# A change to a kernel

A Trainium2 kernel in Tile. Each change is traced through the code before it is run; then its result is given, and at the end why.

## The inputs

From the reference program:

~~~python
kernel_name = 'mk_prb_d2_jaxref_r8_40acb0'
~~~

The reference program's inputs, by name, type and shape:

~~~text
L0_attn_x: float32 [4, 512, 128]
L0_attn_W_disp: float32 [128, 256]
L0_attn_W_val: float32 [128, 128]
L0_attn_rel_pos_emb: float32 [64, 16]
L0_attn_W_strain: float32 [16, 16]
L0_attn_W_pos: float32 [16, 16]
L0_attn_W_bond: float32 [16, 1]
L0_attn_W_dmg: float32 [16, 16]
L0_attn_b_dmg: float32 [16]
L0_attn_W_dmg_out: float32 [16, 1]
L0_attn_b_dmg_out: float32 [1]
L0_attn_W_cproj: float32 [128, 128]
L0_ffn_scale: float32 [128]
L0_ffn_gate_w: float32 [16, 128]
L0_ffn_gate_b: float32 [16]
L0_ffn_mlp1_w: float32 [16, 256, 128]
L0_ffn_mlp1_b: float32 [16, 256]
L0_ffn_mlp2_w: float32 [16, 128, 128]
L0_ffn_mlp2_b: float32 [16, 128]
L1_attn_w_qkv: float32 [128, 384]
L1_attn_w_out: float32 [128, 128]
L1_ffn_rw1: float32 [128, 512]
L1_ffn_rb1: float32 [512]
L1_ffn_rw2: float32 [512, 8]
L1_ffn_rb2: float32 [8]
L1_ffn_W1: float32 [8, 128, 512]
L1_ffn_b1: float32 [8, 512]
L1_ffn_W2: float32 [8, 512, 128]
L1_ffn_b2: float32 [8, 128]
~~~

## The kernel

This version passes the check below. Parts that the changes do not touch are left out, as marked.

~~~python
import math
from contextlib import ExitStack
import concourse.bass as bass
import concourse.tile as tile
from concourse import mybir
from concourse._compat import with_exitstack
FP = mybir.dt.float32
I32 = mybir.dt.int32
AF = mybir.ActivationFunctionType
ALU = mybir.AluOpType
AX = mybir.AxisListType
PSUM = bass.MemoryType.PSUM
P = 128
B, T, C = 4, 512, 128
NT = B * T // P
TPB = T // P
H = 16
BD = 16
WIN = 64
PADW = T + 4
BW = 192
E0, K0 = 16, 4
E1, K1 = 8, 2
F1 = 512
NS = 2 * TPB
NB = (NS * P * K1 + E1 * (P - 1)) // P
WX = 2 * F1 + 4 + C
LIMIT = 7.0
ALPHA = 1.702
EPS = 1e-5
MASKED = -1.0e30
CONST_COLS = {
    "ident": 128, "hmask": 8, "mask8": 8, "lt16": 256, "lt8": 64, "ones8": 1, "rep": 128,
    "upper": 128, "full": NB, "count": NB, "own": 1, "token": NS, "along": 128,
}
def const_offsets():
    at, offs = 0, {}
    for name, n in CONST_COLS.items():
        offs[name] = (at, at + n)
        at += n
    return offs, at
def shape_constants():
# ... lines 43 to 46 left out
    parts = {
# ... lines 48 to 53 left out
        "rep": (p[:, None] == m[None, :] % BD),
        "upper": p[:, None] < m[None, :],
        "full": np.broadcast_to(P * np.arange(NB)[None], (P, NB)),
        "count": np.broadcast_to(np.arange(NB)[None], (P, NB)),
        "own": p[:, None],
        "token": p[:, None] + P * np.arange(NS)[None, :],
        "along": np.broadcast_to(m[None, :], (P, P)),
    }
    return np.concatenate(
        [np.asarray(parts[k], np.float32).reshape(P, -1) for k in CONST_COLS], axis=1
    )
def woven(*tracks):
    live = [[g, n, 0] for g, n in tracks]
    while live:
        t = min(live, key=lambda v: (v[2] + 1) / v[1])
        t[2] += 1
        if next(t[0], "end") == "end" or t[2] == t[1]:
            live.remove(t)
        yield
def weave(*tracks):
    for _ in woven(*tracks):
        pass
@with_exitstack
def two_layers(ctx: ExitStack, tc: tile.TileContext, w: dict, consts: bass.AP, out: bass.AP):
    nc = tc.nc
    keep = ctx.enter_context(tc.tile_pool(name="keep", bufs=1))
    small = ctx.enter_context(tc.tile_pool(name="small", bufs=2))
    ps_acc = ctx.enter_context(tc.tile_pool(name="ps_acc", bufs=1, space=PSUM))
    ps_f = ctx.enter_context(tc.tile_pool(name="ps_f", bufs=2, space=PSUM))
    dram = ctx.enter_context(tc.tile_pool(name="dram", bufs=1, space=bass.MemoryType.DRAM))
    def bank():
        return ps_f.tile([P, 512], FP, tag="f", name="bank")
    def accbank():
        return ps_acc.tile([P, 512], FP, tag="acc", name="accbank")
    x1 = keep.tile([P, NT, C], FP, name="x1")
    x_in = w["L0_attn_x"].rearrange("b (t p) c -> p b t c", p=P)
    def load_row(b):
        nc.sync.dma_start(out=x1[:, b * TPB:(b + 1) * TPB, :], in_=x_in[:, b])
    load_row(0)
    offs, ncols = const_offsets()
    cst = keep.tile([P, ncols], FP, name="cst")
    nc.scalar.dma_start(out=cst, in_=consts)
    def c_(name):
        return cst[:, offs[name][0]:offs[name][1]]
    ident = c_("ident")
    w_disp = keep.tile([C, H * BD], FP, name="w_disp")
    nc.scalar.dma_start(out=w_disp, in_=w["L0_attn_W_disp"])
    bonds = keep.tile([BD, 35], FP, name="bonds")
# ... lines 102 to 106 left out
    b_out = keep.tile([P, 1], FP, name="b_out")
    nc.sync.dma_start(out=b_out, in_=w["L0_attn_b_dmg_out"].partition_broadcast(P))
    w_pos = keep.tile([BD, BD], FP, name="w_pos")
    nc.sync.dma_start(out=w_pos, in_=w["L0_attn_W_pos"])
    rel = keep.tile([WIN, BD], FP, name="rel")
    nc.sync.dma_start(out=rel, in_=w["L0_attn_rel_pos_emb"])
    rows = keep.tile([5, 128], FP, name="rows")
    nc.sync.dma_start(out=rows[0:4, :], in_=w["L1_ffn_rb1"].rearrange("(c f) -> c f", f=128))
    nc.sync.dma_start(out=rows[4:5, :], in_=w["L0_ffn_scale"][None, :])
    gate_w = keep.tile([E0, C], FP, name="gate_w")
    nc.sync.dma_start(out=gate_w, in_=w["L0_ffn_gate_w"])
    b1_0 = keep.tile([E0, 256], FP, name="b1_0")
    nc.sync.dma_start(out=b1_0, in_=w["L0_ffn_mlp1_b"])
    gate_b = keep.tile([P, E0], FP, name="gate_b")
    nc.sync.dma_start(out=gate_b, in_=w["L0_ffn_gate_b"].partition_broadcast(P))
    w_val = keep.tile([C, C], FP, name="w_val")
    nc.sync.dma_start(out=w_val, in_=w["L0_attn_W_val"])
    b2_0 = keep.tile([E0, C], FP, name="b2_0")
# ... lines 125 to 127 left out
    w_cproj = keep.tile([C, C], FP, name="w_cproj")
    nc.sync.dma_start(out=w_cproj, in_=w["L0_attn_W_cproj"])
    rw2 = keep.tile([P, 4, E1], FP, name="rw2")
    nc.sync.dma_start(out=rw2, in_=w["L1_ffn_rw2"].rearrange("(c p) e -> p c e", p=P))
    rb2 = keep.tile([P, E1], FP, name="rb2")
    nc.sync.dma_start(out=rb2, in_=w["L1_ffn_rb2"].partition_broadcast(P))
    eps = keep.tile([P, 1], FP, name="eps")
    nc.vector.memset(eps, EPS)
    top = keep.tile([P, 1], FP, name="top")
# ... lines 137 to 139 left out
    brep = keep.tile([P, 35], FP, name="brep")
    nc.scalar.copy(brep, pst[:, 0:35])
    hmask = c_("hmask")
    blocks = keep.tile([P, 2, P], FP, name="blocks")
    place = keep.tile([P, 2, 35], FP, name="place")
# ... lines 145 to 154 left out
    w_posrep = keep.tile([BD, 8, BD], FP, name="w_posrep")
# ... lines 156 to 158 left out
    relT = keep.tile([BD, WIN], FP, name="relT")
# ... lines 160 to 162 left out
    posb = keep.tile([P, WIN], FP, name="posb")
    nc.scalar.copy(posb, pst[:, 0:WIN])
    def layernorm(b, dst, pin=False):
        mv = small.tile([P, TPB, 2], FP, tag="mv", name="mv")
        for i in range(TPB):
            st = small.tile([P, 6], FP, tag="st", name="st")
            ins = nc.vector.bn_stats(st, x1[:, b * TPB + i, :])
            if pin and not i:
                tc.keep_in_program_order(ins)
            nc.vector.bn_aggr(mv[:, i, :], st)
        rs = inv_sqrt(mv[:, :, 1], 1.0)
        for i in range(TPB):
            nc.vector.tensor_scalar(
                dst[:, i, :], x1[:, b * TPB + i, :], mv[:, i, 0:1], rs[:, i:i + 1],
                ALU.subtract, ALU.mult,
            )
    def inv_sqrt(src, scale):
        sd = small.tile([P, TPB], FP, tag="sd", name="sd")
        nc.scalar.activation(sd, src, AF.Sqrt, bias=eps, scale=scale)
        rs = small.tile([P, TPB], FP, tag="rs", name="rs")
        nc.vector.reciprocal(rs, sd)
        return rs
    def transposed(src):
        pt = bank()
        for i in range(TPB):
            nc.tensor.transpose(pt[:, i * P:(i + 1) * P], src[:, i, :], ident)
        return pt
    def routes(pool, tag, g, n, k, less, dst, picks=None):
        shape = [P, TPB, n, n]
        both = pool.tile([P, 2, TPB, n * n], FP, tag=tag, name="both")
        gt, eq = both[:, 0], both[:, 1]
        other = g[:, :, None, :].to_broadcast(shape)
        own = g[:, :, :, None].to_broadcast(shape)
        gt4 = gt.rearrange("p t (a b) -> p t a b", a=n)
        eq4 = eq.rearrange("p t (a b) -> p t a b", a=n)
        nc.vector.tensor_tensor(gt4, other, own, ALU.is_gt)
        nc.vector.tensor_tensor(eq4, other, own, ALU.is_equal)
        nc.vector.tensor_tensor(eq, eq, less[:, None, :].to_broadcast([P, TPB, n * n]), ALU.mult)
        nc.vector.tensor_tensor(gt, gt, eq, ALU.add)
        rank = small.tile([P, TPB, n], FP, tag=f"rank{n}", name="rank")
        nc.vector.tensor_reduce(rank, gt4, AX.X, ALU.add)
        rank, ranks = rank if picks is None else picks, rank
        nc.vector.tensor_scalar(rank, ranks, float(k), None, ALU.is_lt)
        mx = small.tile([P, TPB], FP, tag="rmx", name="rmx")
        nc.vector.tensor_reduce(mx, g, AX.X, ALU.max)
        nc.vector.tensor_tensor(dst, g, mx[:, :, None].to_broadcast([P, TPB, n]), ALU.subtract)
        nc.scalar.activation(dst, dst, AF.Exp)
        nc.vector.tensor_tensor(dst, dst, rank, ALU.mult)
        nc.vector.tensor_reduce(mx, dst, AX.X, ALU.add)
        nc.vector.reciprocal(mx, mx)
        nc.vector.tensor_tensor(dst, dst, mx[:, :, None].to_broadcast([P, TPB, n]), ALU.mult)
    def route_rows(pool, route, n, store, scale):
        pt = bank()
        for i in range(TPB):
            nc.tensor.transpose(pt[:n, i * P:(i + 1) * P], route[:, i, :], ident)
        rT = pool.tile([n, T], FP, tag=f"rT{n}", name="rT", bufs=1)
        nc.scalar.copy(rT, pt[:n, :])
        rs = rT
        if scale != 1.0:
            rs = pool.tile([n, T], FP, tag=f"rs{n}", name="rs", bufs=1)
            nc.scalar.mul(rs, pt[:n, :], scale)
        nc.sync.dma_start(out=store, in_=rs)
        return rT
    def rows_of(b):
        return x1[:, b * TPB:(b + 1) * TPB, :].rearrange("p t c -> p (t c)")
    def add_rows(b, py):
        nc.vector.tensor_tensor(rows_of(b), rows_of(b), py, ALU.add)
    chain = ctx.enter_context(tc.tile_pool(name="chain", bufs=2))
    wp = ctx.enter_context(tc.tile_pool(name="wp", bufs=2))
    xT = keep.tile([C, B * T], FP, name="xT")
    ROW = 8 * T
    by_t = dram.tile([P + 1, ROW], FP, name="by_t")
    by_s = dram.tile([T, H * BW], FP, name="by_s")
    wT_all = dram.tile([E0, P, 3 * P], FP, name="wT_all")
    route_d = [[dram.tile([n, T], FP, name=f"route{n}_{b}") for b in range(B)] for n in (E0,)]
    va = [keep.tile([P, H, 32], FP, name=f"va{i}") for i in range(2)]
# ... lines 239 to 241 left out
    def band_values(b, valn):
        o = chain.tile([P, TPB, C], FP, tag="o", name="o", bufs=1)
        for st in range(TPB):
            f = wp.tile([P, 8, P], FP, tag="f", name="f")
# ... lines 246 to 253 left out
            g = wp.tile([P, H, WIN], FP, tag="g", name="g", bufs=1)
# ... lines 255 to 268 left out
            for half in range(2):
                wb = wp.tile([P, 8, BW], FP, tag="w", name="wb")
# ... lines 271 to 297 left out
            avs = chain.tile([P, 4, P], FP, tag="avs", name="avs", bufs=1)
# ... lines 299 to 302 left out
            rd = small.tile([P, H, 1], FP, tag="rd0", name="rd")
# ... lines 304 to 309 left out
        pt = transposed(o)
        oT = chain.tile([C, T], FP, tag="avs", name="oT", bufs=1)
        nc.scalar.copy(oT, pt)
        yield
        py = bank()
# ... lines 315 to 319 left out
    def paced(mm):
        if pace:
            tc.add_manual_dep(
                mm.ins, pace[-1].ins.name,
                mybir.DependencyInfo(mybir.DependencyClass.NoSync, mybir.DependencyReason.DATA),
                reason="experts spread over the steps",
            )
    class Pairs:
        pass
    sets, part_of = {}, {}
    ones = keep.tile([P, P], FP, name="ones")
    nc.gpsimd.memset(ones, 1.0)
    xs_d = [dram.tile([NS * P, C], FP, name=f"xs{s}") for s in range(2)]
    ys_d = [dram.tile([NB * P, C], FP, name=f"ys{s}") for s in range(2)]
    def begin(b, pool, deep):
        if b not in part_of:
            made = sets[b // 2] = Pairs()
            made.gates = chain.tile([P, NS, E1], FP, tag="gates", name="gates")
            made.picks = chain.tile([P, NS, E1], FP, tag="picks", name="picks")
            part_of[b] = part_of[b + 1] = made
        own = slice(b % 2 * TPB, (b % 2 + 1) * TPB)
        xn = chain.tile([P, TPB, C], FP, tag="o", name="xn", bufs=1)
        rw1 = pool.tile([P, WX], FP, tag="wx", name="rw1", bufs=deep)[:, 0:F1]
        nc.sync.dma_start(out=rw1, in_=w["L1_ffn_rw1"])
        layernorm(b, xn)
        nc.sync.dma_start(
            out=xs_d[b // 2][b % 2 * T:(b % 2 + 1) * T, :].rearrange("(t p) c -> p t c", p=P), in_=xn
        )
        yield
        pt = transposed(xn)
        nc.scalar.copy(xT[:, b * T:(b + 1) * T], pt)
        yield
        hs = []
        for c in range(4):
            ph = bank()
            paced(nc.tensor.matmul(ph, rw1[:, c * P:(c + 1) * P], xT[:, b * T:(b + 1) * T], start=True, stop=True))
            h = chain.tile([P, T], FP, tag="h", name="h", bufs=4)
            nc.scalar.activation(h, ph, AF.Relu, bias=cols[:, c:c + 1])
            hs.append(h)
            if c % 2:
                yield
        pg = bank()
        for i in range(TPB):
            for c in range(4):
                nc.tensor.matmul(
                    pg[:, i * E1:(i + 1) * E1], hs[c][:, i * P:(i + 1) * P], rw2[:, c, :],
                    start=(c == 0), stop=(c == 3),
                )
        scores = small.tile([P, TPB, E1], FP, tag="scores1", name="scores1")
        nc.vector.tensor_tensor(
            scores, pg[:, :TPB * E1].rearrange("p (t e) -> p t e", e=E1),
            rb2[:, None, :].to_broadcast([P, TPB, E1]), ALU.add,
        )
        routes(
            small, "pairs", scores, E1, K1, c_("lt8"), part_of[b].gates[:, own, :], part_of[b].picks[:, own, :]
        )
        yield
    def pairs(s, pool, deep):
        m = sets[s]
        shape = [P, NS, E1]
        picks, gates = m.picks, m.gates
        pt = bank()
        flat = picks.rearrange("p t e -> p (t e)")
        nc.tensor.matmul(pt[:, 0:NS * E1], c_("upper"), flat, start=True, stop=True)
        nc.tensor.matmul(pt[:, NS * E1:2 * NS * E1], ones, flat, start=True, stop=True)
        inside = pt[:, 0:NS * E1].rearrange("p (t e) -> p t e", e=E1)
        pre = pool.tile([P, NS + 1, E1], FP, tag="pre", name="pre")
# ... lines 387 to 392 left out
        t64 = pool.tile([P, E1, NS], FP, tag="t64", name="t64")
# ... lines 394 to 396 left out
        blk = pool.tile([P, 3, E1], FP, tag="blk", name="blk")
        nc.vector.tensor_reduce(blk[:, 0, :], t64, AX.X, ALU.add)
        t8 = pool.tile([P, E1, E1], FP, tag="t8", name="t8")
# ... lines 400 to 404 left out
        off = pool.tile(shape, FP, tag="off", name="off")
# ... lines 406 to 411 left out
        two = pool.tile([P, 2, NS, E1], FP, tag="two", name="two")
        nc.vector.tensor_tensor(two[:, 0], off, picks, ALU.mult)
        nc.vector.scalar_tensor_tensor(two[:, 1], off, far, picks, ALU.subtract, ALU.mult)
        ends = pool.tile([P, 2, NS], FP, tag="ends", name="ends")
        nc.vector.tensor_reduce(ends[:, 0, :], two[:, 0], AX.X, ALU.max)
        nc.vector.tensor_reduce(ends[:, 1, :], two[:, 1], AX.X, ALU.min)
        at = pool.tile([P, 2, NS], FP, tag="at", name="at")
        place_ = pool.tile([P, 2, NS], I32, tag="place", name="place_")
# ... lines 420 to 425 left out
        at = at.rearrange("p k t -> p (k t)")
        n2 = 2 * NS
        wide = [P, n2, NB]
        tb = chain.tile([P, T], FP, tag="h", name="tb", bufs=4)[:, 0:n2 * NB].rearrange("p (n j) -> p n j", j=NB)
        in_blk = pool.tile([P, 2, n2], FP, tag="in_blk", name="in_blk")
        count = c_("count")[:, None, :].to_broadcast(wide)
        nc.vector.tensor_tensor(
            tb, at[:, :, None].to_broadcast(wide), c_("full")[:, None, :].to_broadcast(wide), ALU.is_ge
        )
        nc.vector.tensor_reduce(in_blk[:, 0, :], tb, AX.X, ALU.add)
        nc.vector.tensor_scalar(in_blk[:, 0, :], in_blk[:, 0, :], 1.0, None, ALU.subtract)
        nc.vector.scalar_tensor_tensor(in_blk[:, 1, :], in_blk[:, 0, :], -float(P), at, ALU.mult, ALU.add)
        nc.vector.tensor_tensor(tb, in_blk[:, 0, :, None].to_broadcast(wide), count, ALU.is_equal)
        nc.vector.tensor_tensor(
            tb.rearrange("p (k t) j -> p k t j", k=2), tb.rearrange("p (k t) j -> p k t j", k=2),
            c_("token")[:, None, :, None].to_broadcast([P, 2, NS, NB]), ALU.mult,
        )
        pt = bank()
        for t in range(n2):
            if not t % 4:
                sel = pool.tile([P, 4, P], FP, tag="sel", name="sel", bufs=2)
                nc.vector.tensor_tensor(
                    sel, in_blk[:, 1, t:t + 4, None].to_broadcast([P, 4, P]),
                    c_("along")[:, None, :].to_broadcast([P, 4, P]), ALU.is_equal,
                )
            nc.tensor.matmul(pt[:, 0:NB], sel[:, t % 4, :], tb[:, t, :], start=(t == 0), stop=(t == n2 - 1))
        whose = pool.tile([P, NB], I32, tag="whose", name="whose")
        nc.vector.tensor_copy(whose, pt[:, 0:NB])
        xs, ys = xs_d[s], ys_d[s]
        yield
        tj = chain.tile([P, T], FP, tag="h", name="tj", bufs=4)[:, 0:NB * E1].rearrange("p (j e) -> p j e", e=E1)
        nc.vector.tensor_tensor(
            tj, blk[:, 2:3, :].to_broadcast([P, NB, E1]), c_("count")[:, :, None].to_broadcast([P, NB, E1]), ALU.is_le
        )
        be = pool.tile([P, NB], FP, tag="be", name="be")
        nc.vector.tensor_reduce(be, tj, AX.X, ALU.add)
        nc.vector.tensor_scalar(be, be, float(P), float(P * (E1 - 1)), ALU.mult, ALU.min)
        which = pool.tile([P, NB], I32, tag="which", name="which")
        nc.vector.tensor_scalar(which, be, c_("own"), None, ALU.add)
        nc.vector.tensor_tensor(two, two, ends[:, :, :, None].to_broadcast([P, 2, NS, E1]), ALU.is_equal)
        nc.vector.tensor_tensor(two, two, gates[:, None].to_broadcast([P, 2, NS, E1]), ALU.mult)
        gate = pool.tile([P, 2, NS], FP, tag="gate", name="gate")
        nc.vector.tensor_reduce(gate, two, AX.X, ALU.add)
        yield
        wx, xb, xbT = {}, {}, {}
        def fetch(to, rows, index):
            nc.gpsimd.indirect_dma_start(
                out=to, out_offset=None, in_=rows, in_offset=bass.IndirectOffsetOnAxis(ap=index, axis=0)
            )
        def weights(j):
            wx[j] = pool.tile([P, WX], FP, tag="wx", name="wx", bufs=deep)
            fetch(wx[j], w["pair_weights"], which[:, j:j + 1])
        def load(g):
            k = min(2, NB - 2 * g)
            xb[g] = pool.tile([P, 2, C], FP, tag="xb", name="xb", bufs=2)
            for i in range(k):
                fetch(xb[g][:, i, :], xs[:, :], whose[:, 2 * g + i:2 * g + i + 1])
        def turn(g):
            k = min(2, NB - 2 * g)
            pt = bank()
            for i in range(k):
                nc.tensor.transpose(pt[:, i * P:(i + 1) * P], xb[g][:, i, :], ident)
            xbT[g] = pool.tile([C, 2 * P], FP, tag="xbT", name="xbT", bufs=2)
            nc.scalar.copy(xbT[g][:, 0:k * P], pt[:, 0:k * P])
        def second(j, h):
            py = bank()
            for c in range(4):
                nc.tensor.matmul(
                    py[:, 0:C], h[:, c * P:(c + 1) * P], wx[j][:, F1 + c * P:F1 + (c + 1) * P],
                    start=(c == 0), stop=(c == 3),
                )
            y = pool.tile([P, C], FP, tag="y", name="y")
            nc.vector.tensor_tensor(y, py[:, 0:C], wx[j][:, 2 * F1 + 4:WX], ALU.add)
            nc.sync.dma_start(out=ys[j * P:(j + 1) * P, :], in_=y)
# ... lines 500 to 507 left out
        for j in range(NB):
            g = j // 2
            if j + deep < NB:
                weights(j + deep)
            if j % 2 and 2 * (g + 1) < NB:
                turn(g + 1)
                if 2 * (g + 2) < NB:
                    load(g + 2)
            ph = bank()
            for c in range(4):
# ... lines 518 to 520 left out
                )
                if not c:
                    paced(mm)
            h = chain.tile([P, T], FP, tag="h", name="h", bufs=4)
            for c in range(4):
                b1 = wx[j][:, 2 * F1 + c:2 * F1 + c + 1]
                to = h[:, c * P:(c + 1) * P]
                if c % 2:
                    nc.vector.tensor_scalar(to, ph[:, c * P:(c + 1) * P], b1, 0.0, ALU.add, ALU.max)
                else:
                    nc.scalar.activation(to, ph[:, c * P:(c + 1) * P], AF.Relu, bias=b1)
# ... lines 532 to 535 left out
            yield
        second(*late)
        yield
        got = {}
        for g in range(NS // 2 + 1):
            if g < NS // 2:
                got[g] = pool.tile([P, 2, 2, C], FP, tag="sel", name="got", bufs=2)
                for i in range(2):
                    for k in range(2):
                        fetch(got[g][:, i, k, :], ys[:, :], place_[:, k, 2 * g + i:2 * g + i + 1])
            if g:
                for t in range(2 * g - 2, 2 * g):
                    x = x1[:, s * NS + t, :]
                    for k in range(2):
                        nc.vector.scalar_tensor_tensor(
                            x, got[g - 1][:, t % 2, k, :], gate[:, k, t:t + 1], x, ALU.mult, ALU.add
                        )
            yield
    def after(*parts):
        for p in parts:
            yield from p
    with ExitStack() as l0:
        prep = l0.enter_context(tc.tile_pool(name="prep", bufs=1))
        hold = l0.enter_context(tc.tile_pool(name="hold0", bufs=2))
        zp = l0.enter_context(tc.tile_pool(name="zp", bufs=4))
        lp = l0.enter_context(tc.tile_pool(name="lp", bufs=1))
        ap_ = l0.enter_context(tc.tile_pool(name="ap", bufs=2))
        fp = l0.enter_context(tc.tile_pool(name="fp", bufs=2))
        ps_l = l0.enter_context(tc.tile_pool(name="ps_l", bufs=2, space=PSUM))
        ps_g = l0.enter_context(tc.tile_pool(name="ps_g", bufs=3, space=PSUM))
        logits = lp.tile([P, 8, T], FP, name="logits")
        for do in range(1, 8):
            nc.gpsimd.memset(logits[:, do, 0:8 * do], MASKED)
        zero = zp.tile([P, 2048], FP, tag="z", name="zero")
# ... lines 570 to 574 left out
        merged = lp.tile([C, 2, 2, P], FP, name="merged")
        for hg in range(2):
            pt = bank()
            nc.tensor.transpose(pt[:, 0:P], w_disp[:, hg * P:(hg + 1) * P], ident)
            wdT = prep.tile([P, P], FP, tag="wdT", name="wdT")
# ... lines 580 to 584 left out
        ready = {}
        def prepare(b):
            xn = prep.tile([P, TPB, C], FP, tag="xn", name="xn")
            layernorm(b, xn, b > 0)
            pt = transposed(xn)
            xnT = prep.tile([C, T], FP, tag="xnT", name="xnT")
            nc.scalar.copy(xnT, pt)
            yield
            proj = hold.tile([P, 2, 2, PADW], FP, tag="proj", name="proj")
            nc.gpsimd.memset(proj[:, :, :, 0:4], 0.0)
            for kind in (1, 0):
                for hg in range(2):
                    pp = bank()
                    nc.tensor.matmul(pp, merged[:, kind, hg, :], xnT, start=True, stop=True)
                    nc.scalar.copy(proj[:, kind, hg, 4:4 + T], pp)
            ready[b] = [proj]
            yield
            sq = prep.tile([P, TPB, C], FP, tag="sq", name="sq")
            nc.vector.tensor_tensor(sq, xn, xn, ALU.mult)
            ss = small.tile([P, TPB], FP, tag="ss", name="ss")
            nc.vector.tensor_reduce(ss, sq, AX.X, ALU.add)
            rr = inv_sqrt(ss, 1.0 / C)
            for i in range(TPB):
                nc.vector.tensor_scalar_mul(sq[:, i, :], xn[:, i, :], rr[:, i:i + 1])
            xb = x1[:, b * TPB:(b + 1) * TPB, :]
            nc.vector.tensor_tensor(xb, xb, xn, ALU.add)
            yield
            pt = transposed(sq)
            tT = hold.tile([C, T], FP, tag="tT", name="tT")
            nc.scalar.activation(tT, pt, AF.Identity, scale=scale0)
            pv = bank()
            for i in range(TPB):
                nc.tensor.matmul(pv[:, i * P:(i + 1) * P], xnT[:, i * P:(i + 1) * P], w_val, start=True, stop=True)
            valn = chain.tile([P, TPB, C], FP, tag="valn", name="valn")
            nc.scalar.copy(valn.rearrange("p t c -> p (t c)"), pv)
            pg = bank()
            for i in range(TPB):
                nc.tensor.matmul(pg[:, i * E0:(i + 1) * E0], tT[:, i * P:(i + 1) * P], gate_wT, start=True, stop=True)
            scores = small.tile([P, TPB, E0], FP, tag="scores0", name="scores0")
            nc.vector.tensor_tensor(
                scores, pg[:, :TPB * E0].rearrange("p (t e) -> p t e", e=E0),
                gate_b[:, None, :].to_broadcast([P, TPB, E0]), ALU.add,
            )
            yield
            route = small.tile([P, TPB, E0], FP, tag="route0", name="route0")
            routes(zp, "z", scores, E0, K0, c_("lt16"), route)
            rT = route_rows(hold, route, E0, route_d[0][b], LIMIT + 1.0)
            ready[b] += [valn, tT, rT]
            yield
        def band_logits(b):
            proj = ready[b][0]
            mx = ap_.tile([P, T], FP, tag="mx", name="mx", bufs=1)
            for do in range(8):
                lo = 8 * do
                dmg = ap_.tile([P, T], FP, tag="dmg", name="dmg", bufs=1)
                for kind in (1, 0):
                    ps = ps_l.tile([P, T], FP, tag="l", name="lbank")
                    for dd in range(4):
                        t0 = lo + dd
                        n = T - t0
                        z = zp.tile([P, 2, 2, T], FP, tag="z", name="z")
# ... lines 646 to 658 left out
                        with tc.high_priority(offset=4000):
                            for dq in range(2):
                                for hg in range(2):
# ... lines 662 to 666 left out
                                    if not kind and not dq:
                                        tc.add_manual_dep(
# ... lines 669 to 686 left out
            mt = small.tile([P, TPB, H, 2], FP, tag="mt", name="mt")
# ... lines 688 to 692 left out
            mh = small.tile([P, TPB, H], FP, tag="mh", name="mh")
            nc.vector.tensor_tensor(mh, mt[:, :, :, 0], mt[:, :, :, 1], ALU.max)
            me = ap_.tile([P, TPB, 2, H, 4], FP, tag="mx", name="me", bufs=1)
# ... lines 696 to 699 left out
            for half in range(2):
                e = zp.tile([P, 4, T], FP, tag="z", name="e")
# ... lines 702 to 710 left out
        def expert_weights(e, b):
            wT = fp.tile([P, 3, P], FP, tag="wT", name="wT", bufs=3)
# ... lines 713 to 715 left out
            w1 = fp.tile([P, 2, C], FP, tag="w1", name="w1", bufs=1)
            nc.sync.dma_start(out=w1, in_=w["L0_ffn_mlp1_w"][e].rearrange("(i two) h -> i two h", two=2))
            w2 = fp.tile([P, P], FP, tag="w2", name="w2", bufs=1)
# ... lines 719 to 727 left out
        def gated_experts(b):
            _, _, tT, rT = ready[b]
            ya = accbank()
            for i in range(TPB):
                nc.tensor.matmul(
                    ya[:, i * P:(i + 1) * P], rT[:, i * P:(i + 1) * P], b2_0, start=(i == 0), stop=False
                )
            late = []
            def finish(e, wT, r8, glu, th, lin):
                nc.vector.scalar_tensor_tensor(lin, lin, 0.0, r8, ALU.min, ALU.add)
                nc.vector.scalar_tensor_tensor(lin, th, 1.0, lin, ALU.add, ALU.mult)
                nc.vector.scalar_tensor_tensor(lin, glu, LIMIT, lin, ALU.subtract, ALU.mult)
                for i in range(TPB):
                    nc.tensor.matmul(
                        ya[:, i * P:(i + 1) * P], lin[:, i * P:(i + 1) * P], wT[:, 2, :],
                        start=False, stop=(e == E0 - 1 and i == TPB - 1),
                    )
            ahead = expert_weights(0, b)
            for e in range(E0):
                wT = ahead
                r8 = fp.tile([P, T], FP, tag="r8", name="r8")
                nc.sync.dma_start(out=r8, in_=route_d[0][b][e].partition_broadcast(P))
                pg = ps_g.tile([P, T], FP, tag="g", name="gbank")
                nc.tensor.matmul(pg, wT[:, 0, :], tT, start=True, stop=True)
                glu = fp.tile([P, T], FP, tag="glu", name="glu")
                nc.scalar.activation(glu, pg, AF.Relu, bias=b_glu[:, e:e + 1], scale=-1.0)
                th = fp.tile([P, T], FP, tag="th", name="th")
                nc.scalar.activation(th, glu, AF.Tanh, bias=top, scale=-0.5 * ALPHA)
                pl = ps_g.tile([P, T], FP, tag="g", name="gbank")
                nc.tensor.matmul(pl, wT[:, 1, :], tT, start=True, stop=True)
                lin = fp.tile([P, T], FP, tag="lin", name="lin")
                nc.scalar.activation(lin, pl, AF.Relu, bias=b_lin[:, e:e + 1])
                if e + 1 < E0:
                    ahead = expert_weights(e + 1, b)
                if late:
                    finish(*late)
                late = (e, wT, r8, glu, th, lin)
                yield
            finish(*late)
            add_rows(b, ya)
# ... lines 768 to 770 left out
        half_b_out = keep.tile([P, 1], FP, name="half_b_out")
# ... lines 772 to 774 left out
        cols = keep.tile([P, 5], FP, name="cols")
# ... lines 776 to 782 left out
        gbt = keep.tile([P, 3, E0], FP, name="gbt")
# ... lines 784 to 786 left out
        b_lin = keep.tile([P, E0], FP, name="b_lin")
        nc.vector.tensor_scalar_add(b_lin, gbt[:, 2, :], -LIMIT)
        pq = l0.enter_context(tc.tile_pool(name="pairs0", bufs=1))
        both = after(begin(1, pq, 2), pairs(0, pq, 2))
        for b in range(B):
# ... lines 792 to 796 left out
            if b:
                first.append((band_values(b - 1, ready[b - 1][1]), 23))
            if b == 1:
                second.append((begin(0, pq, 2), 6))
            if b == 2:
                second.append((both, 19))
            if b == 3:
                first.append((both, 24))
                second.append((after(both, begin(2, pq, 2)), 27))
            if b + 1 < B:
                second.append((prepare(b + 1), 6))
            weave(*first)
            weave(*second)
    ctx1 = ctx.enter_context(ExitStack())
    work = ctx1.enter_context(tc.tile_pool(name="work", bufs=2))
    one = ctx1.enter_context(tc.tile_pool(name="one", bufs=1))
    ep = ctx1.enter_context(tc.tile_pool(name="ep", bufs=2))
    ps_q = ctx1.enter_context(tc.tile_pool(name="ps_q", bufs=1, space=PSUM))
    ps_a = ctx1.enter_context(tc.tile_pool(name="ps_a", bufs=1, space=PSUM))
    def abank():
        return ps_a.tile([P, T], FP, tag="a", name="abank")
    w_qkv = one.tile([C, 3 * C], FP, name="w_qkv")
    nc.sync.dma_start(out=w_qkv, in_=w["L1_attn_w_qkv"])
    w_out = one.tile([C, C], FP, name="w_out")
    nc.sync.dma_start(out=w_out, in_=w["L1_attn_w_out"])
    wqk = one.tile([C, 2, 4, 4, 32], FP, name="wqk")
# ... lines 823 to 828 left out
    qpad = [one.tile([P, 4, T], FP, name=f"qpad{i}") for i in range(2)]
    kpad = [one.tile([P, 4, T], FP, name=f"kpad{i}") for i in range(2)]
# ... lines 831 to 835 left out
    qk_d = dram.tile([2, C, T], FP, name="qk_d")
    vaug = [one.tile([P, TPB, H, 32], FP, name=f"vaug{i}") for i in range(2)]
    nmax = [one.tile([P, TPB, 4, 32], FP, name=f"nmax{i}") for i in range(2)]
# ... lines 839 to 842 left out
    FIRST = 4000
    AHEAD = 12
    def full_attention():
# ... lines 846 to 850 left out
        def in_order(mm):
            if last:
                tc.add_manual_dep(
                    mm.ins, last[-1].ins.name,
                    mybir.DependencyInfo(mybir.DependencyClass.NoSync, mybir.DependencyReason.DATA),
                    reason="products of four tiles stay together",
                )
            last.append(mm)
        def columns(src):
            pt = abank()
            for i in range(TPB):
                nc.tensor.transpose(pt[:, i * P:(i + 1) * P], src[:, i, :], ident)
            return pt
        def values(b):
            pv = abank()
            for i in range(TPB):
                nc.tensor.matmul(
                    pv[:, i * P:(i + 1) * P], xT[:, b * T + i * P:b * T + (i + 1) * P],
                    w_qkv[:, 2 * C:3 * C], start=True, stop=True,
                )
            nc.vector.tensor_copy(
                vaug[b % 2][:, :, :, 0:8], pv.rearrange("p (t h e) -> p t h e", t=TPB, e=8)
            )
            outs[b] = work.tile([P, TPB, C], FP, tag="o1", name="o1")
        def rows_apart(b, s):
# ... lines 876 to 879 left out
            dense = work.tile([P, T], FP, tag="dense", name="dense", bufs=1)
# ... lines 881 to 889 left out
        def queries(n):
            b, g = groups[n]
            pq = abank()
            nc.tensor.matmul(
                pq, wqk[:, 0, g].rearrange("c h e -> c (h e)"), xT[:, b * T:(b + 1) * T], start=True, stop=True
            )
            q[n] = work.tile([P, T], FP, tag="q", name="q")
            nc.scalar.copy(q[n], pq)
        def keys(n):
            b, g = groups[n]
            pk = abank()
            nc.tensor.matmul(
                pk, wqk[:, 1, g].rearrange("c h e -> c (h e)"), xT[:, b * T:(b + 1) * T], start=True, stop=True
            )
            k[n] = work.tile([P, T], FP, tag="k", name="k", bufs=3)
            nc.scalar.activation(k[n], pk, AF.Identity, bias=c_("ones8"))
        def with_maxima(n):
            pt = columns(nmax[n % 2].rearrange("p t h e -> p t (h e)"))
            qa[n] = work.tile([P, T], FP, tag="qa", name="qa")
            nc.vector.tensor_tensor(qa[n], pt, q[n], ALU.add)
        def weigh(n, i):
# ... lines 911 to 921 left out
            if i == TPB - 1:
                avs = work.tile([P, TPB, P], FP, tag="avs1", name="avs1")
                nc.scalar.copy(avs.rearrange("p t n -> p (t n)"), av[n])
                av[n] = avs
        def normalise(n):
            b, g = groups[n]
            pt = columns(av[n])
            rd = small.tile([P, TPB * 4, 1], FP, tag="rd", name="rd")
            nc.vector.reciprocal(rd, pt.rearrange("p (t h e) -> p (t h) e", t=TPB, h=4)[:, :, 8:9])
            nc.vector.tensor_tensor(
                outs[b][:, :, g * 32:(g + 1) * 32].rearrange("p t (h e) -> p t h e", h=4),
                pt.rearrange("p (t h e) -> p t h e", t=TPB, h=4)[:, :, :, 0:8],
                rd.rearrange("p (t h) x -> p t h x", t=TPB).to_broadcast([P, TPB, 4, 8]),
                ALU.mult,
            )
        def turned(b):
            oT = work.tile([C, T], FP, tag="oT1", name="oT1")
            nc.scalar.copy(oT, columns(outs[b]))
            outs[b] = oT
        def project_out(b):
            py = abank()
            for i in range(TPB):
                nc.tensor.matmul(
                    py[:, i * P:(i + 1) * P], outs[b][:, i * P:(i + 1) * P], w_out, start=True, stop=True
                )
            add_rows(b, py)
            if b < 2:
                nc.sync.dma_start(out=x_out[:, b], in_=x1[:, b * TPB:(b + 1) * TPB, :])
        todo = {}
        def at(t, f, *args):
            todo.setdefault(t, []).append((f, args))
        pairs = [(n, i, two) for n in range(len(groups)) for i in range(TPB) for two in (0, 2)]
# ... lines 954 to 983 left out
        for t in range(min(todo), max(todo) + 1):
# ... lines 985 to 988 left out
            for kind, (n, i, two) in [("m", p) for p in ms] + [("x", p) for p in xs]:
                ps = ps_q.tile([P, 2, T], FP, tag=next(tags), name="score")
                for h in range(two, two + 2):
# ... lines 992 to 999 left out
                    if new:
                        for f in before:
                            tc.add_manual_dep(
# ... lines 1003 to 1007 left out
            for kind, n, i, two, ps in work_on[::-1]:
# ... lines 1009 to 1013 left out
                else:
                    if (n, i) not in ex:
                        ex[n, i] = ep.tile([P, 4, T], FP, tag="ex", name="ex")
# ... lines 1017 to 1023 left out
    x_out = out.rearrange("b (t p) c -> p b t c", p=P)
    pq = ctx1.enter_context(tc.tile_pool(name="pairs1", bufs=1))
    weave(
        (full_attention(), 106),
        (after(band_values(B - 1, ready[B - 1][1]), begin(B - 1, pq, 3), pairs(1, pq, 3)), 22 + 5 + 58 + 2),
    )
    for b in range(2, B):
        nc.sync.dma_start(out=x_out[:, b], in_=x1[:, b * TPB:(b + 1) * TPB, :])
_INS = [
# ... lines 1033 to 1038 left out
def kernel(**inputs):
# ... lines 1040 to 1046 left out
    for name in _INS:
        a = _np.ascontiguousarray(inputs[name])
        arrays[f"in_{name}"] = a
        args[name] = nc.dram_tensor(f"in_{name}", a.shape, _mybir.dt.from_np(a.dtype), kind="ExternalInput").ap()
# ... lines 1051 to 1057 left out
    args["pair_weights"] = nc.dram_tensor("pair_weights", (E1 * P, WX), FP, kind="ExternalInput").ap()
    arrays["shape_constants"] = shape_constants()
    consts = nc.dram_tensor(
        "shape_constants", arrays["shape_constants"].shape, FP, kind="ExternalInput"
    ).ap()
    out = nc.dram_tensor("out_0", (B, T, C), FP, kind="ExternalOutput").ap()
# ... lines 1064 to 1068 left out
~~~

## The check

Each version is built for the chip and then run in the instruction-level simulator with its race detector on. The run must end, and the outputs must be finite and agree with the reference within bounds. A version can fail by a data race, a semaphore race, a deadlock, NaN or inf, wrong values, a read of memory that it has not written, or a refusal by the build. The simulator fills memory that was never written with NaN and refuses most reads of bytes that still belong to an earlier tile. Tile gives a tile its slot at its first write; tiles of one tag take their slots in the order in which the code first writes them, while other ready work may be reordered; a deadlock over slots is found when the kernel is built.

## Change 1, to the kernel above

~~~diff
--- before.py
+++ after.py
@@ -22,16 +22,17 @@
 E0, K0 = 16, 4
 E1, K1 = 8, 2
 F1 = 512
-NS = 2 * TPB
-NB = (NS * P * K1 + E1 * (P - 1)) // P
+NS = 3 * TPB
 WX = 2 * F1 + 4 + C
 LIMIT = 7.0
 ALPHA = 1.702
 EPS = 1e-5
 MASKED = -1.0e30
+def blocks_of(tiles):
+    return (tiles * P * K1 + E1 * (P - 1)) // P
 CONST_COLS = {
     "ident": 128, "hmask": 8, "mask8": 8, "lt16": 256, "lt8": 64, "ones8": 1, "rep": 128,
-    "upper": 128, "full": NB, "count": NB, "own": 1, "token": NS, "along": 128,
+    "upper": 128, "full": blocks_of(NS), "count": blocks_of(NS), "own": 1, "token": NS, "along": 128,
 }
 def const_offsets():
     at, offs = 0, {}
@@ -53,8 +54,8 @@
         "ones8": p[:, None] % 32 == 8,
         "rep": (p[:, None] == m[None, :] % BD),
         "upper": p[:, None] < m[None, :],
-        "full": np.broadcast_to(P * np.arange(NB)[None], (P, NB)),
-        "count": np.broadcast_to(np.arange(NB)[None], (P, NB)),
+        "full": np.broadcast_to(P * np.arange(blocks_of(NS))[None], (P, blocks_of(NS))),
+        "count": np.broadcast_to(np.arange(blocks_of(NS))[None], (P, blocks_of(NS))),
         "own": p[:, None],
         "token": p[:, None] + P * np.arange(NS)[None, :],
         "along": np.broadcast_to(m[None, :], (P, P)),
@@ -86,6 +87,7 @@
     def accbank():
         return ps_acc.tile([P, 512], FP, tag="acc", name="accbank")
     x1 = keep.tile([P, NT, C], FP, name="x1")
+    x_out = out.rearrange("b (t p) c -> p b t c", p=P)
     x_in = w["L0_attn_x"].rearrange("b (t p) c -> p b t c", p=P)
     def load_row(b):
         nc.sync.dma_start(out=x1[:, b * TPB:(b + 1) * TPB, :], in_=x_in[:, b])
@@ -324,26 +326,39 @@
                 mybir.DependencyInfo(mybir.DependencyClass.NoSync, mybir.DependencyReason.DATA),
                 reason="experts spread over the steps",
             )
+    pp_ = ctx.enter_context(tc.tile_pool(name="pairs", bufs=1))
     class Pairs:
-        pass
-    sets, part_of = {}, {}
-    ones = keep.tile([P, P], FP, name="ones")
+        def __init__(self, rows):
+            n = f"{rows[0]}"
+            self.rows, self.tiles = rows, TPB * len(rows)
+            self.blocks = blocks_of(self.tiles)
+            self.gates = pp_.tile([P, self.tiles, E1], FP, name="gates" + n)
+            self.picks = pp_.tile([P, self.tiles, E1], FP, name="picks" + n)
+            self.place = pp_.tile([P, 2, self.tiles], I32, name="place" + n)
+            self.gate = pp_.tile([P, 2, self.tiles], FP, name="gate" + n)
+            self.whose = pp_.tile([P, self.blocks], I32, name="whose" + n)
+            self.which = pp_.tile([P, self.blocks], I32, name="which" + n)
+            self.xs = dram.tile([self.tiles * P, C], FP, name="xs" + n)
+            self.ys = dram.tile([self.blocks * P, C], FP, name="ys" + n)
+    early, last_row = Pairs(range(B - 1)), Pairs(range(B - 1, B))
+    part_of = {b: m for m in (early, last_row) for b in m.rows}
+    ones = pp_.tile([P, P], FP, name="ones")
     nc.gpsimd.memset(ones, 1.0)
-    xs_d = [dram.tile([NS * P, C], FP, name=f"xs{s}") for s in range(2)]
-    ys_d = [dram.tile([NB * P, C], FP, name=f"ys{s}") for s in range(2)]
-    def begin(b, pool, deep):
-        if b not in part_of:
-            made = sets[b // 2] = Pairs()
-            made.gates = chain.tile([P, NS, E1], FP, tag="gates", name="gates")
-            made.picks = chain.tile([P, NS, E1], FP, tag="picks", name="picks")
-            part_of[b] = part_of[b + 1] = made
-        own = slice(b % 2 * TPB, (b % 2 + 1) * TPB)
+    ended = []
+    def done(b):
+        ended.append(b)
+        if ended.count(b) == 2:
+            nc.sync.dma_start(out=x_out[:, b], in_=x1[:, b * TPB:(b + 1) * TPB, :])
+    def begin(b, pool):
+        m = part_of[b]
+        at = (b - m.rows[0]) * TPB
+        own = slice(at, at + TPB)
         xn = chain.tile([P, TPB, C], FP, tag="o", name="xn", bufs=1)
-        rw1 = pool.tile([P, WX], FP, tag="wx", name="rw1", bufs=deep)[:, 0:F1]
+        rw1 = pool.tile([C, F1], FP, tag="rw1", name="rw1")
         nc.sync.dma_start(out=rw1, in_=w["L1_ffn_rw1"])
         layernorm(b, xn)
         nc.sync.dma_start(
-            out=xs_d[b // 2][b % 2 * T:(b % 2 + 1) * T, :].rearrange("(t p) c -> p t c", p=P), in_=xn
+            out=m.xs[at * P:(at + TPB) * P, :].rearrange("(t p) c -> p t c", p=P), in_=xn
         )
         yield
         pt = transposed(xn)
@@ -371,11 +386,11 @@
             rb2[:, None, :].to_broadcast([P, TPB, E1]), ALU.add,
         )
         routes(
-            small, "pairs", scores, E1, K1, c_("lt8"), part_of[b].gates[:, own, :], part_of[b].picks[:, own, :]
-        )
-        yield
-    def pairs(s, pool, deep):
-        m = sets[s]
+            small, "pairs", scores, E1, K1, c_("lt8"), m.gates[:, own, :], m.picks[:, own, :]
+        )
+        yield
+    def in_order_of_experts(m, pool):
+        NS, NB = m.tiles, m.blocks
         shape = [P, NS, E1]
         picks, gates = m.picks, m.gates
         pt = bank()
@@ -416,7 +431,7 @@
         nc.vector.tensor_reduce(ends[:, 0, :], two[:, 0], AX.X, ALU.max)
         nc.vector.tensor_reduce(ends[:, 1, :], two[:, 1], AX.X, ALU.min)
         at = pool.tile([P, 2, NS], FP, tag="at", name="at")
-        place_ = pool.tile([P, 2, NS], I32, tag="place", name="place_")
+        place_ = m.place
         for k in range(2):
             nc.vector.tensor_scalar(
                 at[:, k, :], ends[:, k, :], (-1.0, far - 1.0)[k], float(NB * P - 1), ALU.add, ALU.min
@@ -426,11 +441,11 @@
         at = at.rearrange("p k t -> p (k t)")
         n2 = 2 * NS
         wide = [P, n2, NB]
-        tb = chain.tile([P, T], FP, tag="h", name="tb", bufs=4)[:, 0:n2 * NB].rearrange("p (n j) -> p n j", j=NB)
+        tb = pool.tile(wide, FP, tag="tb", name="tb")
         in_blk = pool.tile([P, 2, n2], FP, tag="in_blk", name="in_blk")
-        count = c_("count")[:, None, :].to_broadcast(wide)
+        count = c_("count")[:, None, 0:NB].to_broadcast(wide)
         nc.vector.tensor_tensor(
-            tb, at[:, :, None].to_broadcast(wide), c_("full")[:, None, :].to_broadcast(wide), ALU.is_ge
+            tb, at[:, :, None].to_broadcast(wide), c_("full")[:, None, 0:NB].to_broadcast(wide), ALU.is_ge
         )
         nc.vector.tensor_reduce(in_blk[:, 0, :], tb, AX.X, ALU.add)
         nc.vector.tensor_scalar(in_blk[:, 0, :], in_blk[:, 0, :], 1.0, None, ALU.subtract)
@@ -438,35 +453,33 @@
         nc.vector.tensor_tensor(tb, in_blk[:, 0, :, None].to_broadcast(wide), count, ALU.is_equal)
         nc.vector.tensor_tensor(
             tb.rearrange("p (k t) j -> p k t j", k=2), tb.rearrange("p (k t) j -> p k t j", k=2),
-            c_("token")[:, None, :, None].to_broadcast([P, 2, NS, NB]), ALU.mult,
+            c_("token")[:, None, 0:NS, None].to_broadcast([P, 2, NS, NB]), ALU.mult,
         )
         pt = bank()
         for t in range(n2):
             if not t % 4:
-                sel = pool.tile([P, 4, P], FP, tag="sel", name="sel", bufs=2)
+                sel = chain.tile([P, 4, P], FP, tag="h", name="sel", bufs=4)
                 nc.vector.tensor_tensor(
                     sel, in_blk[:, 1, t:t + 4, None].to_broadcast([P, 4, P]),
                     c_("along")[:, None, :].to_broadcast([P, 4, P]), ALU.is_equal,
                 )
             nc.tensor.matmul(pt[:, 0:NB], sel[:, t % 4, :], tb[:, t, :], start=(t == 0), stop=(t == n2 - 1))
-        whose = pool.tile([P, NB], I32, tag="whose", name="whose")
-        nc.vector.tensor_copy(whose, pt[:, 0:NB])
-        xs, ys = xs_d[s], ys_d[s]
-        yield
-        tj = chain.tile([P, T], FP, tag="h", name="tj", bufs=4)[:, 0:NB * E1].rearrange("p (j e) -> p j e", e=E1)
+        nc.vector.tensor_copy(m.whose, pt[:, 0:NB])
+        yield
+        tj = pool.tile([P, NB, E1], FP, tag="tj", name="tj")
         nc.vector.tensor_tensor(
-            tj, blk[:, 2:3, :].to_broadcast([P, NB, E1]), c_("count")[:, :, None].to_broadcast([P, NB, E1]), ALU.is_le
+            tj, blk[:, 2:3, :].to_broadcast([P, NB, E1]), c_("count")[:, 0:NB, None].to_broadcast([P, NB, E1]), ALU.is_le
         )
         be = pool.tile([P, NB], FP, tag="be", name="be")
         nc.vector.tensor_reduce(be, tj, AX.X, ALU.add)
         nc.vector.tensor_scalar(be, be, float(P), float(P * (E1 - 1)), ALU.mult, ALU.min)
-        which = pool.tile([P, NB], I32, tag="which", name="which")
-        nc.vector.tensor_scalar(which, be, c_("own"), None, ALU.add)
+        nc.vector.tensor_scalar(m.which, be, c_("own"), None, ALU.add)
         nc.vector.tensor_tensor(two, two, ends[:, :, :, None].to_broadcast([P, 2, NS, E1]), ALU.is_equal)
         nc.vector.tensor_tensor(two, two, gates[:, None].to_broadcast([P, 2, NS, E1]), ALU.mult)
-        gate = pool.tile([P, 2, NS], FP, tag="gate", name="gate")
-        nc.vector.tensor_reduce(gate, two, AX.X, ALU.add)
-        yield
+        nc.vector.tensor_reduce(m.gate, two, AX.X, ALU.add)
+        yield
+    def experts(m, pool, deep):
+        NS, NB, xs, ys = m.tiles, m.blocks, m.xs, m.ys
         wx, xb, xbT = {}, {}, {}
         def fetch(to, rows, index):
             nc.gpsimd.indirect_dma_start(
@@ -474,12 +487,12 @@
             )
         def weights(j):
             wx[j] = pool.tile([P, WX], FP, tag="wx", name="wx", bufs=deep)
-            fetch(wx[j], w["pair_weights"], which[:, j:j + 1])
+            fetch(wx[j], w["pair_weights"], m.which[:, j:j + 1])
         def load(g):
             k = min(2, NB - 2 * g)
             xb[g] = pool.tile([P, 2, C], FP, tag="xb", name="xb", bufs=2)
             for i in range(k):
-                fetch(xb[g][:, i, :], xs[:, :], whose[:, 2 * g + i:2 * g + i + 1])
+                fetch(xb[g][:, i, :], xs[:, :], m.whose[:, 2 * g + i:2 * g + i + 1])
         def turn(g):
             k = min(2, NB - 2 * g)
             pt = bank()
@@ -507,8 +520,6 @@
         late = None
         for j in range(NB):
             g = j // 2
-            if j + deep < NB:
-                weights(j + deep)
             if j % 2 and 2 * (g + 1) < NB:
                 turn(g + 1)
                 if 2 * (g + 2) < NB:
@@ -525,7 +536,7 @@
             for c in range(4):
                 b1 = wx[j][:, 2 * F1 + c:2 * F1 + c + 1]
                 to = h[:, c * P:(c + 1) * P]
-                if c % 2:
+                if c == 3:
                     nc.vector.tensor_scalar(to, ph[:, c * P:(c + 1) * P], b1, 0.0, ALU.add, ALU.max)
                 else:
                     nc.scalar.activation(to, ph[:, c * P:(c + 1) * P], AF.Relu, bias=b1)
@@ -533,23 +544,27 @@
             if late:
                 second(*late)
             late = (j, h)
+            if j and j - 1 + deep < NB:
+                weights(j - 1 + deep)
             yield
         second(*late)
         yield
         got = {}
         for g in range(NS // 2 + 1):
             if g < NS // 2:
-                got[g] = pool.tile([P, 2, 2, C], FP, tag="sel", name="got", bufs=2)
+                got[g] = chain.tile([P, 2, 2, C], FP, tag="h", name="got", bufs=4)
                 for i in range(2):
                     for k in range(2):
-                        fetch(got[g][:, i, k, :], ys[:, :], place_[:, k, 2 * g + i:2 * g + i + 1])
+                        fetch(got[g][:, i, k, :], ys[:, :], m.place[:, k, 2 * g + i:2 * g + i + 1])
             if g:
                 for t in range(2 * g - 2, 2 * g):
-                    x = x1[:, s * NS + t, :]
+                    x = x1[:, m.rows[0] * TPB + t, :]
                     for k in range(2):
                         nc.vector.scalar_tensor_tensor(
-                            x, got[g - 1][:, t % 2, k, :], gate[:, k, t:t + 1], x, ALU.mult, ALU.add
+                            x, got[g - 1][:, t % 2, k, :], m.gate[:, k, t:t + 1], x, ALU.mult, ALU.add
                         )
+                    if t % TPB == TPB - 1:
+                        done(m.rows[0] + t // TPB)
             yield
     def after(*parts):
         for p in parts:
@@ -786,8 +801,7 @@
         nc.vector.tensor_scalar(gbt[:, 1, :], gbt[:, 1, :], -1.0, LIMIT, ALU.mult, ALU.add)
         b_lin = keep.tile([P, E0], FP, name="b_lin")
         nc.vector.tensor_scalar_add(b_lin, gbt[:, 2, :], -LIMIT)
-        pq = l0.enter_context(tc.tile_pool(name="pairs0", bufs=1))
-        both = after(begin(1, pq, 2), pairs(0, pq, 2))
+        pq = l0.enter_context(tc.tile_pool(name="begin0", bufs=1))
         for b in range(B):
             logits_b, gated_b = band_logits(b), gated_experts(b)
             if not b:
@@ -796,15 +810,11 @@
             second = [(logits_b, 37), (gated_b, 10)]
             if b:
                 first.append((band_values(b - 1, ready[b - 1][1]), 23))
-            if b == 1:
-                second.append((begin(0, pq, 2), 6))
-            if b == 2:
-                second.append((both, 19))
-            if b == 3:
-                first.append((both, 24))
-                second.append((after(both, begin(2, pq, 2)), 27))
+                second.append((begin(b - 1, pq), 6))
             if b + 1 < B:
                 second.append((prepare(b + 1), 6))
+            else:
+                second[-1] = (after(begin(b - 1, pq), in_order_of_experts(early, pq)), 10)
             weave(*first)
             weave(*second)
     ctx1 = ctx.enter_context(ExitStack())
@@ -945,8 +955,7 @@
                     py[:, i * P:(i + 1) * P], outs[b][:, i * P:(i + 1) * P], w_out, start=True, stop=True
                 )
             add_rows(b, py)
-            if b < 2:
-                nc.sync.dma_start(out=x_out[:, b], in_=x1[:, b * TPB:(b + 1) * TPB, :])
+            done(b)
         todo = {}
         def at(t, f, *args):
             todo.setdefault(t, []).append((f, args))
@@ -1021,14 +1030,13 @@
             if t % 2:
                 for _ in range(1 + (t % 8 in (1, 7))):
                     yield
-    x_out = out.rearrange("b (t p) c -> p b t c", p=P)
-    pq = ctx1.enter_context(tc.tile_pool(name="pairs1", bufs=1))
+    pq = ctx1.enter_context(tc.tile_pool(name="experts", bufs=1))
+    first_experts = experts(early, pq, 3)
+    row3 = after(band_values(B - 1, ready[B - 1][1]), begin(B - 1, pq), in_order_of_experts(last_row, pq))
     weave(
         (full_attention(), 106),
-        (after(band_values(B - 1, ready[B - 1][1]), begin(B - 1, pq, 3), pairs(1, pq, 3)), 22 + 5 + 58 + 2),
+        (after(woven((row3, 32), (first_experts, 36)), first_experts, experts(last_row, pq, 3)), 32 + 72 + 36 + 12),
     )
-    for b in range(2, B):
-        nc.sync.dma_start(out=x_out[:, b], in_=x1[:, b * TPB:(b + 1) * TPB, :])
 _INS = [
     "L0_attn_x", "L0_attn_W_disp", "L0_attn_W_val", "L0_attn_rel_pos_emb", "L0_attn_W_strain",
     "L0_attn_W_pos", "L0_attn_W_bond", "L0_attn_W_dmg", "L0_attn_b_dmg", "L0_attn_W_dmg_out",
~~~

### Trace

1. Hunks in order.
 - Constants: `NS = 12`; `NB` becomes `blocks_of(tiles)`; "full" and "count" widen to `blocks_of(12)`.
 - `x_out` moves up.
 - `Pairs` now owns its tiles in pool `pairs` and its DRAM buffers; `early` has rows 0-2, `last_row` has row 3; `done(b)` stores a row at its second call.
 - `begin` gets its own `rw1` tag and writes into `m.xs`, `m.gates`, `m.picks`.
 - `in_order_of_experts` is split from `experts`; `tb` and `tj` leave tag "h" of `chain`, `sel` joins it.
 - `weights` now comes after `second`; three of four relu pieces go to ScalarE; `got` joins tag "h".
 - Layer-0 schedule: `begin(b - 1)` per row, then the ordering of `early` in the last row.
 - Layer-1 schedule: `woven((row3, 32), (first_experts, 36))`, then the remaining experts. The final stores are dropped.

2. Shapes. `blocks_of(12)` is (3072 + 1016)//128 = 31, and `blocks_of(4)` is (1024 + 1016)//128 = 15. The early `tb` is [128, 24, 31], 744 floats, now in its own tile. The position matmul writes 31 columns. `pt` in `in_order_of_experts` takes 2·12·8 = 192 columns, inside one 512-column bank. `sel` steps by four through n2 = 24 or 8, both multiples of four. Slices `0:NB` and `0:NS` of the constants fit 31 and 12. The indices hold.

3. Who writes the moved tensors before they are read? `m.which`, `m.whose`, `m.place` and `m.gate` of `early` are written in the b = 3 weave of layer 0 and read in `experts(early, …)` afterwards. For `last_row`, `row3` writes them, and `experts(last_row, …)` is reached only through `after(woven(...), first_experts, ...)`. `woven` drops `row3` at 32 steps; by the old count "22+5" plus four yields it needs 31. That suspicion closes on the printed counts.

4. Output stores. `done(b)` is called from `project_out(b)` once and from `experts` at t % 4 == 3 once per row. For `early`, t = 3, 7, 11 give rows 0, 1, 2; for `last_row`, t = 3 gives row 3. Each row is stored once, after both adders have been emitted. Sound.

5. Weight slots in `experts`, deep = 3. At j = 1, `second(0)` is emitted and then `weights(3)`, which reuses the slot of `wx[0]`, whose last reader is `second(0)`. At j = 28, `weights(30)` is the last. Each new tile's predecessor is finished in program order, so there is no cycle here.

6. Tag "h" of `chain`, four slots: which tiles live together? `begin` writes hs0, hs1, yields, writes hs2, hs3, yields, and only then issues the `pg` matmuls that read all four. `experts` keeps one h across its yields: `late = (j, h)` is read only by `second(*late)` in the next trip, after the next h has been written. Before the change, one chain ran `begin` and then `pairs`. Now `woven((row3, 32), (first_experts, 36))` runs both together. Do they overlap at that point?

7. Step numbers. `row3` yields 22 times in `band_values` (by the old count), then 23 is the store of xn, 24 is xT, 25 is hs0 and hs1, 26 is hs2 and hs3, 27 is `pg`. `woven` picks the smallest (done+1)/n. At row3 step 25, 25/32 = 0.781, so 28 expert steps have run; at 26, 29; at 27, 30. The expert loop has 31 trips, each with a yield, so the loop is still running at j about 27 to 29. Lines 500 to 507 are left out; a yield there would only make j smaller. A `band_values` one yield longer still falls inside the loop.

8. The slots by hand, with j = 28 the trip between steps 25 and 26.
 - Before step 25: h27 is live (late).
 - Step 25: hs0, hs1. Live: h27, hs0, hs1.
 - Trip 28: h28 takes the fourth slot; then `second(27)` frees h27.
 - Step 26: hs2 takes that slot. Live: hs0, hs1, h28, hs2. hs3 needs a fifth.
 
 hs0 to hs2 are released only by the `pg` matmuls, whose set includes hs3. h28 is released by `second(28)`, emitted in trip 29 after the write of h29.

9. Can reordering rescue it by running `second(28)` before hs3? It needs `py = bank()`, tag "f" of `ps_f`, two slots, taken in code order. That order is: begin's `ph` for c = 3, then (trip 29, odd) the `turn(30//2)` bank, then `ph` of trip 29, then `py` of `second(28)`. The `turn` bank is drained by its copy and returns. The `ph` for c = 3 is held until the activation that writes hs3, which is waiting. The `ph` of trip 29 is drained only by writing h29, which comes behind hs3 in tag "h". Both "f" slots are thus held, and `py` cannot be written.

10. The cycle: hs3 waits for h28's slot; h28 waits for `second(28)`; `second(28)` waits for an "f" slot; those are held by the `ph` feeding hs3 and the `ph` feeding h29, which stands behind hs3. Would another phase avoid it? With an expert trip not between steps 25 and 26, the late h plus hs0 to hs2 still fill four slots and hs3 still waits for a later `second`. If `pg` were emitted before trip 29, it would itself take an "f" slot in place of `ph`, and need hs3. No interleave inside the loop escapes, its last trip apart.

11. Remaining places. In layer 0 `begin` is woven with `logits_b`, `gated_b` and `prepare`, whose printed lines use no tag "h"; `sel` follows `begin` in one chain, so four slots suffice. `got` holds two at a time, after the last h. The three-to-one relu split is legal on ScalarE with a [P, 1] bias. The space total is not formed here.

12. Weighing. Indices, stores and weight slots hold. The one fault found is the five live tiles on four "h" slots, closed into a ring by the two "f" banks. It does not depend on data or timing, and it would be met while the kernel is built. The forecast is a deadlock over slots; what remains uncertain is the exact yield count in the lines left out of `band_values`.

Verdict before the run: it deadlocks (chance of passing: 11 in 100).

### Result

The version deadlocked.

~~~text
DeadlockException: Deadlock detected!
Tile wx_7117 (needed by I-7120, InstDMACopy from kernel.py::485) is waiting for a slot of tag 'wx' (without tag= or offset=, a tile's tag is its name) of pool 'experts' (bufs=3); all of that tag's slots are held by wx_6818, wx_6936, wx_7005.
Tile xb_7467 (needed by I-7470, InstDMACopy from kernel.py::485) is waiting for a slot of tag 'xb' (without tag= or offset=, a tile's tag is its name) of pool 'experts' (bufs=2); all of that tag's slots are held by xb_7052, xb_7292.
Tile h_7103 (needed by I-7104, InstActivation from kernel.py::372) is waiting for a slot of tag 'h' (without tag= or offset=, a tile's tag is its name) of pool 'chain' (bufs=4); all of that tag's slots are held by h_6951, h_7011, h_7015, h_7064.
Tile bank_7109 (needed by I-7110, InstMatmult from kernel.py::506) is waiting for a slot of tag 'f' of pool 'ps_f' (bufs=2); all of that tag's slots are held by bank_7101, bank_7105.
Tile abank_8963 (needed by I-8964, InstMatmult from kernel.py::872) is waiting for a slot of tag 'a' of pool 'ps_a' (bufs=1); all of that tag's slots are held by abank_8813.
If the tiles on a line above must be live at the same time, raise bufs= for their tag or give some of them another tag.
  line 1072, in kernel: with _tile.TileContext(nc) as tc:
~~~

## Trying a fix

Steps 6 to 10 found the fault. h_7103, written by the activation at line 372, waits on four held "h" slots; the second product's bank_7109, line 506, waits behind bank_7101 and bank_7105. The numbering suggests that h_7103 is likely hs2, since h_7011 and h_7015 look like hs0 and hs1. The experts' tiles need slots of their own.

~~~diff
--- before.py
+++ after.py
@@ -533,5 +533,5 @@
                 if not c:
                     paced(mm)
-            h = chain.tile([P, T], FP, tag="h", name="h", bufs=4)
+            h = pool.tile([P, T], FP, tag="eh", name="h", bufs=2)
             for c in range(4):
                 b1 = wx[j][:, 2 * F1 + c:2 * F1 + c + 1]
@@ -553,5 +553,5 @@
         for g in range(NS // 2 + 1):
             if g < NS // 2:
-                got[g] = chain.tile([P, 2, 2, C], FP, tag="h", name="got", bufs=4)
+                got[g] = pool.tile([P, 2, 2, C], FP, tag="eh", name="got", bufs=2)
                 for i in range(2):
                     for k in range(2):
~~~

The row keeps four "h" slots for its four hidden tiles and then sel. The experts alternate over two "eh" slots: each h follows the second product of the tile two before, and got[g] follows the reads of got[g - 2]. Code order then never needs a fifth slot. The new tag adds 4 KiB per partition in layer 1, where sel no longer takes 4 KiB from the pool. The full space total and the wait on abank_8963 remain the main risks. Chance of passing: 82 in 100.

The patched version was refused by the build.

~~~text
ValueError: Not enough space for pool "experts" with 26.21875 kb per partition, max_allocated=0 in MemoryType.SB. There was 24.125 kb per partition left
  Pool allocated at kernel.py:1033
  line 1073, in kernel: two_layers(tc, args, consts, out)
~~~

### A second try, on top of the first

The run never reached scheduling. The first patch moved the experts' tiles to a tag that asked for too much: pool "experts" needs 26.21875 kb and 24.125 kb is left. The two "eh" slots are 4 kb of that; without them the pool needs 22.21875 kb, and even one 2 kb slot more would miss. The first fault therefore needs a repair without new space. Its code order holds two experts' tiles and four hidden tiles of begin, six on four slots, since the left-out line 532 is likely a yield before second. But while begin makes hidden tiles 2 and 3, two slots of chain of the same size lie idle: "o", once xn is transposed and stored, and "avs", once band_values has projected oT. Hidden tiles 2 and 3 can use them, leaving two "h" slots to the experts.

~~~diff
--- before.py
+++ after.py
@@ -369,5 +369,5 @@
             ph = bank()
             paced(nc.tensor.matmul(ph, rw1[:, c * P:(c + 1) * P], xT[:, b * T:(b + 1) * T], start=True, stop=True))
-            h = chain.tile([P, T], FP, tag="h", name="h", bufs=4)
+            h = chain.tile([P, T], FP, tag=("h", "h", "o", "avs")[c], name="h", bufs=(4, 4, 1, 1)[c])
             nc.scalar.activation(h, ph, AF.Relu, bias=cols[:, c:c + 1])
             hs.append(h)
@@ -533,5 +533,5 @@
                 if not c:
                     paced(mm)
-            h = pool.tile([P, T], FP, tag="eh", name="h", bufs=2)
+            h = chain.tile([P, T], FP, tag="h", name="h", bufs=4)
             for c in range(4):
                 b1 = wx[j][:, 2 * F1 + c:2 * F1 + c + 1]
@@ -553,5 +553,5 @@
         for g in range(NS // 2 + 1):
             if g < NS // 2:
-                got[g] = pool.tile([P, 2, 2, C], FP, tag="eh", name="got", bufs=2)
+                got[g] = chain.tile([P, 2, 2, C], FP, tag="h", name="got", bufs=4)
                 for i in range(2):
                     for k in range(2):
~~~

The pool is back at 22.21875 kb, under 24.125, and chain does not grow. At most two tiles of begin and two of the experts hold "h"; sel comes after begin, got after the last h. Each use of "o" and "avs" follows the last read of the tile before it, as band_values and begin run one after the other in both layers. Risks are a left-out use of these tags and the unexplained wait on abank_8963. Chance of passing: 85 in 100.

The patched version passed the check.

The run confirms that two "h" slots for `begin` and two for `experts` suffice, without new space; it was not made on a chip. The patch cures the fault. It gives up some overlap: the next users of "o" and "avs" wait for the `pg` matmuls. "needs a repair without new space" is too strong: 1.90625 kb was free, and shrinking another tile could have made room. Line 532's yield and the projection in lines 315 to 319 were guesses at left-out lines.

## Why change 1 failed

A tile whose tag has every slot held waits, and the check section has tiles of one tag first written in code order. An order of the code that needs more tiles at once than the tag has slots cannot be scheduled if the instruction that frees one needs another shared slot, such as a PSUM bank, held by the waiters. Before the change, `after(...)` ran `begin` and `pairs` one after the other in layer 1.

The second rule came from the first try: a pool must fit in what the pools already open leave of each partition, and that is refused before anything is scheduled.

On a chip. The build stops while the instructions are being ordered, so no program exists and nothing reaches a chip.

The trace in hindsight. The forecast was right. Step 6 decided it: four "h" slots, two producers, `second` emitted late; step 9 added the two "f" banks.

False details follow. Step 6, "keeps one h across its yields": h_7064 and the `second` that frees h_6951 lie on either side of `begin`'s step, so line 532 is likely a yield, and there the loop holds two, the late h and the current one. Step 7, "j about 27 to 29": the weights 72 and 36 for 31 and 15 trips fit two yields a trip, so j is likely 13. Step 8, "hs3 needs a fifth": the message's order makes it likely hs2. Step 8 also places "`second(27)` frees h27" before `begin`'s next step; that `second` likely came after it and never got its bank. Step 9, "The `ph` of trip 29": bank_7105 is likely `begin`'s own ph, and the blocked `py` likely follows it with no `turn` bank between. Step 10 repeats hs3 and the `ph` feeding h29. Step 12, "five live tiles": with two tiles of the experts and four of `begin`, the code order likely asks for six.

Steps 3, 7 and 8 leaned on left-out yields. Step 10's "No interleave inside the loop escapes" was not run. Step 11 left the space total open, and the first try met that limit; the patched version stays within it by reusing "o" and "avs".

To carry over. When two generators that ran in sequence are woven together, add up the tiles of each shared tag that both hold across their yields, then check whether the instruction that frees one needs another shared slot, such as a PSUM bank, held by the waiters. Before adding slots as the repair, check the space left for the pool, and look for slots of the same size that lie idle at that point.
